# A change to a kernel

A Trainium2 kernel in raw Bass for eight cores. Each change is traced through the code before it is run; then its result is given, and at the end why.

## The inputs

From the reference program:

~~~python
kernel_name = 'mk_seq_postln_d1_jaxref_4096_a33fb0'
def setup_inputs(seed: int = 0):
    np.random.seed(seed)
    _w = jnp.asarray
    def _L0_attn_setup():
        import jax, jax.numpy as jnp
        import numpy as np
        BH = 32
        BW = 32
        key = jax.random.key(seed)
        k1, k2, k3, k4 = jax.random.split(key, 4)
        B, S, K, N = (2, 2048, 4096, 4096)
        data = jax.random.normal(k1, (B, S, K), dtype=jnp.float32)
        weight = jax.random.normal(k2, (N, K), dtype=jnp.float32) * 0.02
        bias = jax.random.normal(k3, (N,), dtype=jnp.float32) * 0.02
        Nb, Kb = (N // BH, K // BW)
        block_on = jax.random.uniform(k4, (Nb, Kb)) < 0.3
        mask = jnp.repeat(jnp.repeat(block_on, BH, axis=0), BW, axis=1).astype(jnp.int32)
        return {'data': data, 'mask': mask, 'weight': weight, 'bias': bias}
    _L0_attn_in = _L0_attn_setup()
    def _L0_ffn_setup():
        import jax, jax.numpy as jnp
        import numpy as np
        E = 8
        R = 16
        TOP_K = 2
        SCALING = 32.0 / 16.0
        D_IN = 4096
        D_OUT = 4096
        key = jax.random.key(seed)
        ks = jax.random.split(key, 6)
        x = jax.random.normal(ks[0], (4, 2048, D_IN), jnp.float32)
        Wb = jax.random.normal(ks[1], (D_OUT, D_IN), jnp.float32) * 0.02
        bias = jax.random.normal(ks[2], (D_OUT,), jnp.float32) * 0.02
        Wr = jax.random.normal(ks[3], (E, D_IN), jnp.float32) * 0.01
        A = jax.random.normal(ks[4], (E, R, D_IN), jnp.float32) * (1.0 / np.sqrt(D_IN))
        Bm = jax.random.normal(ks[5], (E, D_OUT, R), jnp.float32) * 0.01
        return {'x': x, 'Wb': Wb, 'bias': bias, 'Wr': Wr, 'A': A, 'Bm': Bm}
    _L0_ffn_in = _L0_ffn_setup()
    _d = {
        "L0_attn_data": _L0_attn_in["data"],
        "L0_attn_mask": _L0_attn_in["mask"],
        "L0_attn_weight": _L0_attn_in["weight"],
        "L0_attn_bias": _L0_attn_in["bias"],
        "L0_ffn_Wb": _L0_ffn_in["Wb"],
        "L0_ffn_bias": _L0_ffn_in["bias"],
        "L0_ffn_Wr": _L0_ffn_in["Wr"],
        "L0_ffn_A": _L0_ffn_in["A"],
        "L0_ffn_Bm": _L0_ffn_in["Bm"],
    }
    _x0 = _d["L0_attn_data"]
    _d["L0_attn_data"] = jax.random.normal(jax.random.fold_in(jax.random.key(seed), 1), (4, 4096, 4096), dtype=_x0.dtype)
    del _x0
    return _d
~~~

## The kernel

This version passes the check below.

~~~python
import contextlib
import numpy as np
import ml_dtypes
import concourse.bass as bass
import concourse.mybir as mybir
from concourse.bass_utils import run_bass_kernel_spmd
F32 = mybir.dt.float32
BF16 = mybir.dt.bfloat16
I32 = mybir.dt.int32
AX = mybir.AxisListType.X
ALU = mybir.AluOpType
AF = mybir.ActivationFunctionType
BF = ml_dtypes.bfloat16
D = 4096
KT = D // 128
T = 2048
TW = 512
NTC = T // TW
E = 8
R = 16
ER = E * R
EPS = 1e-5
NCORES = 8
NW = 4
WT = KT + 1
NB = 4
NST = 4
NXR = 4
NSQ = 2
NO = 4
GRP = 4
def make_units():
    u = [(0, n, tc) for tc in range(4) for n in range(GRP)]
    u += [(0, n, tc) for n in range(GRP, KT - GRP) for tc in range(4)]
    u += [(0, n, tc) for tc in range(4) for n in range(KT - GRP, KT)]
    u += [(1, n, tc) for tc in (0, 1) for n in range(GRP)]
    u += [(1, n, tc) for n in range(GRP, KT) for tc in (0, 1)]
    u += [(2, n, tc) for n in range(KT - GRP) for tc in (2, 3)]
    u += [(2, n, tc) for tc in (2, 3) for n in range(KT - GRP, KT)]
    return u
UNITS = make_units()
NO_OF = {u: i + 1 for i, u in enumerate(UNITS)}
L1_UNITS = 128
L2A_END = 192
NUNITS = len(UNITS)
def tile_no(ph, n):
    return ph * KT + n
LAST_OF_TILE = {}
for _i, (_ph, _n, _tc) in enumerate(UNITS):
    LAST_OF_TILE[tile_no(_ph, _n)] = _i + 1
def build_program():
    nc = bass.Bass("TRN2", target_bir_lowering=False,
                   dynamic_dma_scratch_size=8192)
    def dram_in(name, shape, dt=F32):
        return nc.dram_tensor(name, shape, dt, kind="ExternalInput").ap()
    xk = dram_in("xk", [NTC, 8, 128, 4 * TW])
    xr = dram_in("xr", [KT, NTC, 128, TW])
    mask = dram_in("mask", [KT, 128, 4096], I32)
    w0 = dram_in("w0", [KT, 128, KT * 128])
    wb = dram_in("wb", [KT, 128, WT * 128])
    ba = dram_in("ba", [128, KT])
    bf_ = dram_in("bf", [128, KT])
    wr = dram_in("wr", [128, KT * E])
    am = dram_in("am", [128, KT * ER])
    out = nc.dram_tensor("out", [NTC, KT, 128, TW], F32,
                         kind="ExternalOutput").ap()
    rdr = nc.dram_tensor("rdr", [NTC, KT, 128, TW], BF16, kind="Internal").ap()
    udr = nc.dram_tensor("udr", [2, KT, 128, TW], BF16, kind="Internal").ap()
    identc = nc.inline_tensor(np.eye(128, dtype=BF), name="identc").ap()
    onesc = nc.inline_tensor(np.ones((128, 128), dtype=np.float32),
                             name="onesc").ap()
    selm = np.zeros((128, E), dtype=np.float32)
    for j in range(4):
        selm[32 * j:32 * j + E] = np.eye(E, dtype=np.float32)
    selc = nc.inline_tensor(selm, name="selc").ap()
    with contextlib.ExitStack() as st:
        sem = lambda name: st.enter_context(nc.semaphore(name))
        sbuf = lambda name, shape, dt: st.enter_context(
            nc.sbuf_tensor(name, shape, dt))
        psum = lambda name: st.enter_context(
            nc.psum_tensor(name, [128, 512], F32))
        X = sbuf("X", [128, NTC * KT * TW], BF16)
        wt = [sbuf(f"wt{i}", [128, WT * 128], BF16) for i in range(NW)]
        ovA = sbuf("ovA", [128, 4096], BF16)
        ovB = sbuf("ovB", [128, 4096], BF16)
        mstg = [ovA[:, i * 2048:(i + 1) * 2048] for i in range(2)]
        at = ovA[:, :]
        ostg = [ovA[:, i * 1024:(i + 1) * 1024].bitcast(F32) for i in range(NO)]
        xres = [ovB[:, i * 1024:(i + 1) * 1024].bitcast(F32)
                for i in range(NXR)]
        g_t = ovB[:, 0:2048]
        wx = ovB[:, 2048:2560]
        wnx = ovB[:, 2560:3072]
        stg = [sbuf(f"stg{i}", [128, TW], BF16) for i in range(NST)]
        S1 = sbuf("S1", [128, T], F32)
        S2 = sbuf("S2", [128, T], F32)
        sq = [sbuf(f"sq{i}", [128, TW], F32) for i in range(NSQ)]
        tmp = sbuf("tmp", [128, 2 * TW], F32)
        rstd = sbuf("rstd", [128, TW], F32)
        nmr = sbuf("nmr", [128, TW], F32)
        lgT = sbuf("lgT", [128, TW], F32)
        ident = sbuf("ident", [128, 128], BF16)
        onesf = sbuf("onesf", [128, 128], F32)
        sel = sbuf("sel", [128, E], F32)
        bat = sbuf("bat", [128, KT], F32)
        bft = sbuf("bft", [128, KT], F32)
        wrt = sbuf("wrt", [128, KT * E + 24], BF16)
        bs = sbuf("bs", [128, 4], F32)
        q = sbuf("q", [128, 4], F32)
        m1 = sbuf("m1", [128, 4], F32)
        dlt = sbuf("dlt", [128, 4 * E], F32)
        exr = sbuf("exr", [128, 4 * E], F32)
        lm = sbuf("lm", [128, 4 * E], F32)
        m2 = sbuf("m2", [128, 4], F32)
        msk = sbuf("msk", [128, 4 * E], F32)
        wv = sbuf("wv", [128, 4 * E], F32)
        smr = sbuf("smr", [128, 4], F32)
        rsr = sbuf("rsr", [128, 4], F32)
        wn = sbuf("wn", [128, 4 * E], BF16)
        pm = [psum(f"pm{i}") for i in range(NB)]
        ph_ = psum("ph")
        plog = psum("plog")
        pstA = psum("pstA")
        pstB = psum("pstB")
        def xt(tc, kt):
            o = (tc * KT + kt) * TW
            return X[:, o:o + TW]
        def xpiece(tc, p):
            o = (tc * KT + 4 * p) * TW
            return X[:, o:o + 4 * TW]
        s_x = [[sem(f"s_x{tc}_{p}") for p in range(8)] for tc in range(NTC)]
        s_r = [[sem(f"s_r{tc}_{p}") for p in range(8)] for tc in range(NTC)]
        s_w = [sem(f"s_w{i}") for i in range(NW)]
        s_mask = [sem(f"s_mask{i}") for i in range(2)]
        s_xres = [sem(f"s_xres{i}") for i in range(NXR)]
        s_spill = [sem(f"s_spill{i}") for i in range(NST)]
        s_urel = [sem(f"s_urel{i}") for i in range(NST)]
        s_out = [sem(f"s_out{i}") for i in range(NO)]
        s_at = sem("s_at")
        s_wr = sem("s_wr")
        s_const = [sem(f"s_const{i}") for i in range(5)]
        s_zero = sem("s_zero")
        s_mred = sem("s_mred")
        s_wm = sem("s_wm")
        s_unit = sem("s_unit")
        s_evict = sem("s_evict")
        s_s1 = sem("s_s1")
        s_sq = sem("s_sq")
        s_s2 = sem("s_s2")
        s_st = sem("s_st")
        s_var = sem("s_var")
        s_ln = sem("s_ln")
        s_rstd = sem("s_rstd")
        s_x1 = sem("s_x1")
        s_h = sem("s_h")
        s_lg = sem("s_lg")
        s_lgc = sem("s_lgc")
        s_tok = sem("s_tok")
        s_dlt = sem("s_dlt")
        s_exp = sem("s_exp")
        s_wn = sem("s_wn")
        s_wexp = sem("s_wexp")
        s_wx = sem("s_wx")
        s_g = sem("s_g")
        s_fin = sem("s_fin")
        s_v = sem("s_v")
        block = st.enter_context(nc.Block())
        @block.gpsimd
        def _(g):
            def load_mask(n):
                for h in range(2):
                    k = 2 * n + h
                    if k >= 2:
                        g.wait_ge(s_mred, k - 1)
                    g.dma_start(mstg[h], mask[n, :, h * 2048:(h + 1) * 2048]
                                ).then_inc(s_mask[h], 16)
            def load_w(ph, n):
                i = tile_no(ph, n)
                if i >= NW:
                    g.wait_ge(s_unit, LAST_OF_TILE[i - NW])
                if ph == 0:
                    g.dma_start(wt[i % NW][:, 0:KT * 128], w0[n, :, :]
                                ).then_inc(s_w[i % NW], 16)
                else:
                    g.dma_start(wt[i % NW][:, :], wb[n, :, :]
                                ).then_inc(s_w[i % NW], 16)
            def load_x(tc, p):
                g.dma_start(xpiece(tc, p), xk[tc, p, :, :]
                            ).then_inc(s_x[tc][p], 16)
            load_mask(0)
            load_w(0, 0)
            for p in range(8):
                load_x(0, p)
            load_mask(1)
            load_w(0, 1)
            for p in range(4):
                load_x(1, p)
            load_mask(2)
            load_w(0, 2)
            for p in range(4, 8):
                load_x(1, p)
            load_mask(3)
            load_w(0, 3)
            for tc in (2, 3):
                for p in range(8):
                    load_x(tc, p)
            for n in range(GRP, KT):
                load_mask(n)
                load_w(0, n)
            g.wait_ge(s_mred, 2 * KT)
            g.dma_start(at, am).then_inc(s_at, 16)
            g.wait_ge(s_zero, 1)
            g.dma_start(wrt[:, 0:KT * E], wr).then_inc(s_wr, 16)
            for ph in (1, 2):
                for n in range(KT):
                    load_w(ph, n)
        @block.sync
        def _(sy):
            sy.dma_start(bat[:, :], ba).then_inc(s_const[0], 16)
            sy.dma_start(bft[:, :], bf_).then_inc(s_const[1], 16)
            sy.dma_start(ident[:, :], identc).then_inc(s_const[2], 16)
            sy.dma_start(onesf[:, :], onesc).then_inc(s_const[3], 16)
            sy.dma_start(sel[:, :], selc).then_inc(s_const[4], 16)
            def reload(tc):
                sy.wait_ge(s_unit, NO_OF[(0, KT - 1, tc)])
                for p in range(8):
                    for kt in range(4 * p, 4 * p + 4):
                        i = NO_OF[(0, kt, tc)] - 1
                        sy.wait_ge(s_spill[i % NST], 16 * (i // NST + 1))
                    sy.dma_start(
                        xpiece(tc, p).rearrange("p (k t) -> p k t", t=TW),
                        rdr[tc, 4 * p:4 * p + 4, :, :].transpose([1, 0, 2])
                    ).then_inc(s_r[tc][p], 16)
            for i in range(L1_UNITS):
                _ph, n, tc = UNITS[i]
                if i >= NXR:
                    sy.wait_ge(s_evict, i - NXR + 1)
                sy.dma_start(xres[i % NXR], xr[n, tc, :, :]
                             ).then_inc(s_xres[i % NXR], 16)
                for c in range(3):
                    if i + 1 - NXR == NO_OF[(0, KT - 1, c)]:
                        reload(c)
            reload(3)
            for k in range(64 + 64):
                if k < 64:
                    i = NO_OF[(1, k % KT, k // KT)] - 1
                    sy.wait_ge(s_spill[i % NST], 16 * (i // NST + 1))
                    if k >= NST:
                        sy.wait_ge(s_fin, k - NST + 1)
                    else:
                        sy.wait_ge(s_spill[k % NST], 16 * (L2A_END // NST))
                        sy.wait_ge(s_s1, L2A_END)
                        sy.wait_ge(s_sq, L2A_END)
                    sy.dma_start(stg[k % NST][:, :], udr[k // KT, k % KT, :, :]
                                 ).then_inc(s_urel[k % NST], 16)
                if k >= NST:
                    j = k - NST
                    sy.wait_ge(s_fin, j + 1)
                    sy.dma_start(out[j // KT, j % KT, :, :], ostg[j % NO]
                                 ).then_inc(s_out[j % NO], 16)
            for j in range(124, 128):
                sy.wait_ge(s_fin, j + 1)
                sy.dma_start(out[j // KT, j % KT, :, :], ostg[j % NO]
                             ).then_inc(s_out[j % NO], 16)
            for s in s_out:
                sy.wait_ge(s, 16 * 128 // NO)
        @block.tensor
        def _(t):
            def stats(k, tc):
                t.wait_ge(s_s1, NO_OF[(0, KT - 1, tc)] if k < 4 else
                          NO_OF[(1 if tc < 2 else 2, KT - 1, tc)])
                t.wait_ge(s_s2, NO_OF[(0, KT - 1, tc)] if k < 4 else
                          NO_OF[(1 if tc < 2 else 2, KT - 1, tc)])
                if k == 0:
                    t.wait_ge(s_const[3], 16)
                else:
                    t.wait_ge(s_var, k)
                t.matmul(pstA[:, :], onesf[:, :], S1[:, tc * TW:(tc + 1) * TW],
                         start=True, stop=True)
                t.matmul(pstB[:, :], onesf[:, :], S2[:, tc * TW:(tc + 1) * TW],
                         start=True, stop=True).then_inc(s_st, 1)
            def low_rank(tc):
                if tc == 0:
                    t.wait_ge(s_at, 16)
                    t.wait_ge(s_wr, 16)
                else:
                    t.wait_ge(s_g, tc)
                for kt in range(KT):
                    if kt % 2 == 0:
                        t.wait_ge(s_x1, tc * 16 + kt // 2 + 1)
                    mm = t.matmul(ph_[:, :], at[:, kt * ER:(kt + 1) * ER],
                                  xt(tc, kt), start=(kt == 0),
                                  stop=(kt == KT - 1))
                mm.then_inc(s_h, 1)
                for kt in range(KT):
                    j = kt % 4
                    mm = t.matmul(plog[32 * j:32 * j + 32, :],
                                  wrt[:, kt * E:kt * E + 32], xt(tc, kt),
                                  start=(kt < 4), stop=(kt >= KT - 4))
                mm.then_inc(s_lg, 1)
            def by_token(tc):
                if tc == 0:
                    t.wait_ge(s_const[4], 16)
                t.wait_ge(s_lgc, tc + 1)
                for b in range(4):
                    mm = t.matmul(pstA[:, b * E:(b + 1) * E],
                                  lgT[:, b * 128:(b + 1) * 128], sel[:, :],
                                  start=True, stop=True)
                mm.then_inc(s_tok, 1)
            def expand(tc):
                if tc == 0:
                    t.wait_ge(s_const[2], 16)
                t.wait_ge(s_wn, tc + 1)
                for b in range(4):
                    mm = t.matmul(plog[:, b * 128:(b + 1) * 128],
                                  wnx[:, b * ER:(b + 1) * ER], ident[:, :],
                                  start=True, stop=True)
                mm.then_inc(s_wexp, 1)
            for i, (ph, n, tc) in enumerate(UNITS):
                slot = tile_no(ph, n) % NW
                w = wt[slot]
                first = ph > 0 and n == 0
                if ph == 1 and n == 0:
                    low_rank(tc)
                if (ph, n, tc) == (2, 0, 2):
                    low_rank(2)
                    t.wait_ge(s_lgc, 3)
                if (ph, n, tc) == (2, 0, 3):
                    low_rank(3)
                if ph == 0:
                    t.wait_ge(s_wm, n + 1)
                else:
                    t.wait_ge(s_w[slot], 16 * (tile_no(ph, n) // NW + 1))
                if i >= NB:
                    t.wait_ge(s_evict, i - NB + 1)
                bank = pm[i % NB]
                for kt in range(KT):
                    if ph == 0 and n == 0 and kt % 4 == 0:
                        t.wait_ge(s_x[tc][kt // 4], 16)
                    mm = t.matmul(bank[:, :], w[:, kt * 128:(kt + 1) * 128],
                                  xt(tc, kt), start=(kt == 0),
                                  stop=(ph == 0 and kt == KT - 1))
                    if first and kt == 5:
                        by_token(tc)
                    if first and kt == 28:
                        expand(tc)
                if ph > 0:
                    if first:
                        t.wait_ge(s_g, tc + 1)
                    mm = t.matmul(bank[:, :], w[:, KT * 128:(KT + 1) * 128],
                                  g_t[:, tc * TW:(tc + 1) * TW],
                                  start=False, stop=True)
                mm.then_inc(s_unit, 1)
                no = i + 1
                if no == 117:
                    stats(0, 0)
                if no == 122:
                    stats(1, 1)
                if no == 135:
                    stats(2, 2)
                if no == 144:
                    stats(3, 3)
                if no == 195:
                    stats(4, 0)
                if no == 212:
                    stats(5, 1)
                if no == 253:
                    stats(6, 2)
            stats(7, 3)
        @block.vector
        def _(v):
            vn = [0]
            def step(inst):
                inst.then_inc(s_v, 1)
                vn[0] += 1
                v.wait_ge(s_v, vn[0])
            def mask_tile(n):
                for h in range(2):
                    v.wait_ge(s_mask[h], 16 * (n + 1))
                    v.tensor_reduce(
                        bs[:, 2 * h:2 * h + 2].unsqueeze(2),
                        mstg[h].rearrange("p (b e) -> p b e", e=1024),
                        AX, ALU.add).then_inc(s_mred, 1)
                v.wait_ge(s_mred, 2 * n + 2)
                step(v.tensor_scalar(q[:, :], bs[:, :], 0.0, None, ALU.is_gt))
                slot = n % NW
                v.wait_ge(s_w[slot], 16 * (n // NW + 1))
                w = wt[slot][:, 0:KT * 128].rearrange("p (k m) -> p k m", m=128)
                for b in range(4):
                    wsl = w[:, :, b * 32:(b + 1) * 32]
                    mm = v.tensor_scalar(wsl, wsl, q[:, b:b + 1], None, ALU.mult)
                    if b < 3:
                        mm.then_inc(s_v, 1)
                        vn[0] += 1
                    else:
                        v.wait_ge(s_v, vn[0])
                        mm.then_inc(s_wm, 1)
            def evict(i):
                ph, n, tc = UNITS[i]
                bank = pm[i % NB]
                v.wait_ge(s_unit, i + 1)
                if ph == 2:
                    dst = xt(tc - 2, n)
                else:
                    dst = stg[i % NST][:, :]
                    if i >= NST:
                        v.wait_ge(s_s1, i - NST + 1)
                        v.wait_ge(s_sq, i - NST + 1)
                        v.wait_ge(s_spill[i % NST], 16 * (i // NST))
                if ph == 0:
                    v.wait_ge(s_xres[i % NXR], 16 * (i // NXR + 1))
                    v.scalar_tensor_tensor(
                        dst, bank[:, :], bat[:, n:n + 1], xres[i % NXR],
                        ALU.add, ALU.add).then_inc(s_evict, 1)
                else:
                    v.scalar_tensor_tensor(
                        dst, bank[:, :], bft[:, n:n + 1], xt(tc, n),
                        ALU.add, ALU.add).then_inc(s_evict, 1)
                sl = slice(tc * TW, (tc + 1) * TW)
                v.wait_ge(s_evict, i + 1)
                v.wait_ge(s_s1, i)
                if n == 0:
                    v.tensor_copy(S1[:, sl], dst).then_inc(s_s1, 1)
                else:
                    v.tensor_tensor(S1[:, sl], S1[:, sl], dst,
                                    ALU.add).then_inc(s_s1, 1)
                v.wait_ge(s_sq, i + 1)
                v.wait_ge(s_s2, i)
                if n == 0:
                    v.tensor_copy(S2[:, sl], sq[i % NSQ][:, :]
                                  ).then_inc(s_s2, 1)
                else:
                    v.tensor_tensor(S2[:, sl], S2[:, sl], sq[i % NSQ][:, :],
                                    ALU.add).then_inc(s_s2, 1)
            def moments(k):
                v.wait_ge(s_st, k + 1)
                if k > 4:
                    v.wait_ge(s_fin, (k - 4) * KT)
                step(v.tensor_scalar(nmr[:, :], pstA[:, :], 1.0 / D, None,
                                     ALU.mult))
                step(v.tensor_tensor(tmp[:, 0:TW], nmr[:, :], nmr[:, :],
                                     ALU.mult))
                step(v.scalar_tensor_tensor(rstd[:, :], pstB[:, :], 1.0 / D,
                                            tmp[:, 0:TW], ALU.mult,
                                            ALU.subtract))
                v.tensor_scalar(rstd[:, :], rstd[:, :], 0.0, EPS,
                                ALU.max, ALU.add).then_inc(s_var, 1)
                v.wait_ge(s_rstd, k + 1)
                step(v.tensor_tensor(nmr[:, :], nmr[:, :], rstd[:, :],
                                     ALU.mult))
            def normalise(tc, p):
                if p % 2 == 0:
                    v.wait_ge(s_r[tc][p // 2], 16)
                o = (tc * KT + 2 * p) * TW
                xs = X[:, o:o + 2 * TW].rearrange("p (k t) -> p k t", t=TW)
                ts = tmp[:, :].rearrange("p (k t) -> p k t", t=TW)
                step(v.tensor_tensor(
                    ts, xs,
                    rstd[:, :].unsqueeze(1).broadcast_to([128, 2, TW]),
                    ALU.mult))
                v.tensor_tensor(
                    xs, ts, nmr[:, :].unsqueeze(1).broadcast_to([128, 2, TW]),
                    ALU.subtract).then_inc(s_x1, 1)
                v.wait_ge(s_x1, tc * 16 + p + 1)
            def copy_logits(tc):
                v.wait_ge(s_lg, tc + 1)
                if tc:
                    v.wait_ge(s_tok, tc)
                v.tensor_copy(lgT[:, :], plog[:, :]).then_inc(s_lgc, 1)
            def route(tc):
                v.wait_ge(s_tok, tc + 1)
                lg = pstA[:, 0:4 * E].rearrange("p (b e) -> p b e", e=E)
                d3 = dlt[:, :].rearrange("p (b e) -> p b e", e=E)
                lm3 = lm[:, :].rearrange("p (b e) -> p b e", e=E)
                wv3 = wv[:, :].rearrange("p (b e) -> p b e", e=E)
                wide = lambda a: a[:, :].unsqueeze(2).broadcast_to([128, 4, E])
                step(v.reduce_max(m1[:, :].unsqueeze(2), lg, axis=AX))
                v.tensor_tensor(d3, lg, wide(m1), ALU.subtract
                                ).then_inc(s_dlt, 1)
                v.wait_ge(s_dlt, tc + 1)
                step(v.tensor_scalar(lm[:, :], dlt[:, :], 0.0, -1e30,
                                     ALU.is_ge, ALU.mult))
                step(v.tensor_tensor(lm[:, :], lm[:, :], dlt[:, :], ALU.add))
                step(v.reduce_max(m2[:, :].unsqueeze(2), lm3, axis=AX))
                step(v.tensor_tensor(
                    msk[:, :].rearrange("p (b e) -> p b e", e=E), d3, wide(m2),
                    ALU.is_ge))
                v.wait_ge(s_exp, tc + 1)
                step(v.tensor_tensor(wv[:, :], exr[:, :], msk[:, :], ALU.mult))
                step(v.reduce_sum(smr[:, :].unsqueeze(2), wv3, axis=AX))
                step(v.reciprocal(rsr[:, :], smr[:, :]))
                step(v.scalar_tensor_tensor(
                    wn[:, :].rearrange("p (b e) -> p b e", e=E), wv3, 2.0,
                    wide(rsr), ALU.mult, ALU.mult))
                if tc:
                    v.wait_ge(s_wexp, tc)
                v.tensor_copy(
                    wnx.rearrange("p (c r) -> p c r", r=R),
                    wn[:, :].unsqueeze(2).broadcast_to([128, 4 * E, R])
                ).then_inc(s_wn, 1)
            def weigh(tc):
                v.wait_ge(s_wx, tc + 1)
                v.wait_ge(s_h, tc + 1)
                v.tensor_tensor(g_t[:, tc * TW:(tc + 1) * TW], ph_[:, :], wx,
                                ALU.mult).then_inc(s_g, 1)
            def final(j):
                tc, n = j // KT, j % KT
                if tc < 2:
                    v.wait_ge(s_urel[j % NST], 16 * (j // NST + 1))
                    src = stg[j % NST][:, :]
                else:
                    src = xt(tc - 2, n)
                if j == 0:
                    v.wait_ge(s_h, 4)
                if j >= NO:
                    v.wait_ge(s_out[j % NO], 16 * (j // NO))
                step(v.tensor_tensor(ostg[j % NO], src, rstd[:, :], ALU.mult))
                v.tensor_tensor(ostg[j % NO], ostg[j % NO], nmr[:, :],
                                ALU.subtract).then_inc(s_fin, 1)
            v.memset(wrt[:, KT * E:KT * E + 24], 0.0).then_inc(s_zero, 1)
            v.wait_ge(s_const[0], 16)
            v.wait_ge(s_const[1], 16)
            fin = 0
            for i, (ph, n, tc) in enumerate(UNITS):
                no = i + 1
                if ph == 0 and tc == 0 and n < GRP:
                    mask_tile(n)
                if ph > 0 and n == 0:
                    if ph == 1 and tc == 0:
                        normalise(1, 14)
                        normalise(1, 15)
                    copy_logits(tc)
                    route(tc)
                    weigh(tc)
                evict(i)
                if no <= 4 * (KT - GRP) - 2 and no >= 14 and (no + 2) % 4 == 0 \
                        and (no + 2) // 4 < KT - GRP:
                    mask_tile((no + 2) // 4)
                if no in (108, 110, 112, 114):
                    mask_tile(KT - GRP + (no - 108) // 2)
                if no == 117:
                    moments(0)
                if 118 <= no <= 123:
                    for p in range(3 * (no - 118), min(16, 3 * (no - 117))):
                        normalise(0, p)
                if no == 123:
                    moments(1)
                if 124 <= no <= 128:
                    for p in range(3 * (no - 124), min(14, 3 * (no - 123))):
                        normalise(1, p)
                if no == 135:
                    moments(2)
                if 136 <= no <= 143:
                    normalise(2, 2 * (no - 136))
                    normalise(2, 2 * (no - 136) + 1)
                if no == 144:
                    moments(3)
                if 145 <= no <= 152:
                    normalise(3, 2 * (no - 145))
                    normalise(3, 2 * (no - 145) + 1)
                if no == 195:
                    moments(4)
                if no == 212:
                    moments(5)
                if 196 <= no <= 211 or 213 <= no <= 228:
                    final(fin)
                    final(fin + 1)
                    fin += 2
                if no == 253:
                    moments(6)
                if 254 <= no <= 255:
                    for _ in range(4):
                        final(fin)
                        fin += 1
            while fin < 96:
                final(fin)
                fin += 1
            moments(7)
            while fin < 128:
                final(fin)
                fin += 1
        @block.scalar
        def _(sc):
            from concourse.hw_specs import get_activation_tables
            for idx, (nm, funcs) in enumerate(
                    get_activation_tables(nc.m.arch).items()):
                if nm == "natural_log_exp_and_others":
                    sc.add_instruction(mybir.InstLoadActFuncSet(
                        name=nc.get_next_instruction_name(),
                        act_func_set_id=idx, ins=[], outs=[]))
                    break
            def deviation(k):
                sc.wait_ge(s_var, k + 1)
                sc.activation(rstd[:, :], rstd[:, :], AF.Ln).then_inc(s_ln, 1)
                sc.wait_ge(s_ln, k + 1)
                sc.activation(rstd[:, :], rstd[:, :], AF.Exp, scale=-0.5
                              ).then_inc(s_rstd, 1)
            def exponentials(tc):
                sc.wait_ge(s_dlt, tc + 1)
                sc.activation(exr[:, :], dlt[:, :], AF.Exp).then_inc(s_exp, 1)
                sc.wait_ge(s_wexp, tc + 1)
                if tc:
                    sc.wait_ge(s_g, tc)
                sc.activation(wx, plog[:, :], AF.Copy).then_inc(s_wx, 1)
            for i, (ph, n, tc) in enumerate(UNITS):
                no = i + 1
                if ph > 0 and n == 0:
                    exponentials(tc)
                src = xt(tc - 2, n) if ph == 2 else stg[i % NST][:, :]
                sc.wait_ge(s_evict, no)
                if i >= NSQ:
                    sc.wait_ge(s_s2, i - NSQ + 1)
                sc.activation(sq[i % NSQ][:, :], src, AF.Square
                              ).then_inc(s_sq, 1)
                if ph == 0:
                    sc.dma_start(rdr[tc, n, :, :], src
                                 ).then_inc(s_spill[i % NST], 16)
                if ph == 1:
                    sc.dma_start(udr[tc, n, :, :], src
                                 ).then_inc(s_spill[i % NST], 16)
                if no in (117, 123, 135, 144, 195, 212, 253):
                    deviation((117, 123, 135, 144, 195, 212, 253).index(no))
            deviation(7)
    return nc
def kernel(L0_attn_data, L0_attn_mask, L0_attn_weight, L0_attn_bias,
           L0_ffn_Wb, L0_ffn_bias, L0_ffn_Wr, L0_ffn_A, L0_ffn_Bm):
    f32 = lambda a: np.asarray(a, dtype=np.float32)
    cont = np.ascontiguousarray
    x = f32(L0_attn_data).reshape(NCORES, NTC, TW, D)
    w0 = f32(L0_attn_weight).reshape(KT, 128, 128, 32).transpose(0, 2, 3, 1)
    mask = np.asarray(L0_attn_mask, dtype=np.int32).reshape(
        KT, 4, 32, 128, 32).transpose(0, 3, 1, 2, 4)
    wb = f32(L0_ffn_Wb).reshape(KT, 128, KT, 128).transpose(0, 3, 2, 1)
    bm = f32(L0_ffn_Bm).reshape(E, KT, 128, R).transpose(1, 0, 3, 2)
    wb = np.concatenate([wb, bm.reshape(KT, ER, 1, 128)], axis=2)
    common = {
        "mask": cont(mask.reshape(KT, 128, 4096)),
        "w0": cont(w0.reshape(KT, 128, KT * 128)),
        "wb": cont(wb.reshape(KT, 128, WT * 128)),
        "ba": cont(f32(L0_attn_bias).reshape(KT, 128).T),
        "bf": cont(f32(L0_ffn_bias).reshape(KT, 128).T),
        "wr": cont(f32(L0_ffn_Wr).reshape(E, KT, 128).transpose(2, 1, 0)
                   .reshape(128, KT * E)),
        "am": cont(f32(L0_ffn_A).reshape(ER, KT, 128).transpose(2, 1, 0)
                   .reshape(128, KT * ER)),
    }
    in_maps = []
    for c in range(NCORES):
        m = dict(common)
        xc = x[c]
        m["xk"] = cont(xc.reshape(NTC, TW, 128, 8, 4).transpose(0, 3, 2, 4, 1)
                       .reshape(NTC, 8, 128, 4 * TW))
        m["xr"] = cont(xc.reshape(NTC, TW, KT, 128).transpose(2, 0, 3, 1))
        in_maps.append(m)
    nc = build_program()
    res = run_bass_kernel_spmd(nc, in_maps, core_ids=list(range(NCORES)))
    shards = [np.asarray(r["out"]).transpose(0, 3, 1, 2).reshape(T, D)
              for r in res.results]
    full = np.concatenate(shards, axis=0)
    return full.reshape(L0_attn_data.shape[0], L0_attn_data.shape[1], D)
~~~

## The check

Each version is built for the chip and then run in the instruction-level simulator with its race detector on. The run must end, and the outputs must be finite and agree with the reference within bounds. A version can fail by a data race, a semaphore race, a deadlock, NaN or inf, wrong values, a read of memory that it has not written, or a refusal by the build. The simulator fills memory that was never written with NaN and refuses most reads of bytes that still belong to an earlier tile.

## Change 1, to the kernel above

~~~diff
--- before.py
+++ after.py
@@ -32,7 +32,8 @@
 def make_units():
     u = [(0, n, tc) for tc in range(4) for n in range(GRP)]
     u += [(0, n, tc) for n in range(GRP, KT - GRP) for tc in range(4)]
-    u += [(0, n, tc) for tc in range(4) for n in range(KT - GRP, KT)]
+    u += [(0, n, tc) for tc in (0, 1) for n in range(KT - GRP, KT)]
+    u += [(0, n, tc) for n in range(KT - GRP, KT) for tc in (2, 3)]
     u += [(1, n, tc) for tc in (0, 1) for n in range(GRP)]
     u += [(1, n, tc) for n in range(GRP, KT) for tc in (0, 1)]
     u += [(2, n, tc) for n in range(KT - GRP) for tc in (2, 3)]
@@ -41,6 +42,19 @@
 UNITS = make_units()
 NO_OF = {u: i + 1 for i, u in enumerate(UNITS)}
 L1_UNITS = 128
+STATS_AT = (117, 121, 135, 144, 195, 212, 253)
+SUM_AT = {4 * n - 4: n for n in range(GRP, KT - GRP)}
+SUM_AT.update({107: KT - 4, 109: KT - 3, 111: KT - 2, 113: KT - 1})
+CLEAR_AT = {4 * n - 2: n for n in range(GRP, KT - GRP)}
+CLEAR_AT.update({108: KT - 4, 110: KT - 3, 112: KT - 2, 114: KT - 1})
+LOW_RANK_AT = {165: 2, 172: 3}
+NORM_AT = {}
+for _p in range(16):
+    NORM_AT.setdefault(118 + _p // 2, []).append((0, _p))
+    NORM_AT.setdefault(136 + _p // 2, []).append((2, _p))
+    NORM_AT.setdefault(145 + _p // 2, []).append((3, _p))
+for _p in range(4):
+    NORM_AT.setdefault(126 + _p // 2, []).append((1, _p))
 L2A_END = 192
 NUNITS = len(UNITS)
 def tile_no(ph, n):
@@ -106,7 +120,7 @@
         bft = sbuf("bft", [128, KT], F32)
         wrt = sbuf("wrt", [128, KT * E + 24], BF16)
         bs = sbuf("bs", [128, 4], F32)
-        q = sbuf("q", [128, 4], F32)
+        q = [sbuf(f"q{i}", [128, 4], F32) for i in range(2)]
         m1 = sbuf("m1", [128, 4], F32)
         dlt = sbuf("dlt", [128, 4 * E], F32)
         exr = sbuf("exr", [128, 4 * E], F32)
@@ -316,17 +330,22 @@
                                   wnx[:, b * ER:(b + 1) * ER], ident[:, :],
                                   start=True, stop=True)
                 mm.then_inc(s_wexp, 1)
+            def lora(i):
+                ph, n, tc = UNITS[i]
+                w = wt[tile_no(ph, n) % NW]
+                t.matmul(pm[i % NB][:, :], w[:, KT * 128:(KT + 1) * 128],
+                         g_t[:, tc * TW:(tc + 1) * TW],
+                         start=False, stop=True).then_inc(s_unit, 1)
+            routed = None
             for i, (ph, n, tc) in enumerate(UNITS):
                 slot = tile_no(ph, n) % NW
                 w = wt[slot]
-                first = ph > 0 and n == 0
                 if ph == 1 and n == 0:
                     low_rank(tc)
-                if (ph, n, tc) == (2, 0, 2):
-                    low_rank(2)
-                    t.wait_ge(s_lgc, 3)
-                if (ph, n, tc) == (2, 0, 3):
-                    low_rank(3)
+                    routed = (tc, i)
+                if i in LOW_RANK_AT:
+                    low_rank(LOW_RANK_AT[i])
+                    routed = (LOW_RANK_AT[i], i)
                 if ph == 0:
                     t.wait_ge(s_wm, n + 1)
                 else:
@@ -340,32 +359,25 @@
                     mm = t.matmul(bank[:, :], w[:, kt * 128:(kt + 1) * 128],
                                   xt(tc, kt), start=(kt == 0),
                                   stop=(ph == 0 and kt == KT - 1))
-                    if first and kt == 5:
-                        by_token(tc)
-                    if first and kt == 28:
-                        expand(tc)
-                if ph > 0:
-                    if first:
+                    if routed and i == routed[1] and kt == 16:
+                        by_token(routed[0])
+                    if routed and i == routed[1] + 1 and kt == 8:
+                        expand(routed[0])
+                    if kt == 16 and i + 1 in STATS_AT:
+                        k = STATS_AT.index(i + 1)
+                        stats(k, k % 4)
+                if ph == 0:
+                    mm.then_inc(s_unit, 1)
+                elif ph == 1 and n == 0:
+                    pass
+                elif ph == 1 and n == 1 and routed[1] == i - 1:
+                    t.wait_ge(s_g, tc + 1)
+                    lora(i - 1)
+                    lora(i)
+                else:
+                    if (ph, n) == (2, 0):
                         t.wait_ge(s_g, tc + 1)
-                    mm = t.matmul(bank[:, :], w[:, KT * 128:(KT + 1) * 128],
-                                  g_t[:, tc * TW:(tc + 1) * TW],
-                                  start=False, stop=True)
-                mm.then_inc(s_unit, 1)
-                no = i + 1
-                if no == 117:
-                    stats(0, 0)
-                if no == 122:
-                    stats(1, 1)
-                if no == 135:
-                    stats(2, 2)
-                if no == 144:
-                    stats(3, 3)
-                if no == 195:
-                    stats(4, 0)
-                if no == 212:
-                    stats(5, 1)
-                if no == 253:
-                    stats(6, 2)
+                    lora(i)
             stats(7, 3)
         @block.vector
         def _(v):
@@ -374,7 +386,7 @@
                 inst.then_inc(s_v, 1)
                 vn[0] += 1
                 v.wait_ge(s_v, vn[0])
-            def mask_tile(n):
+            def sum_mask(n):
                 for h in range(2):
                     v.wait_ge(s_mask[h], 16 * (n + 1))
                     v.tensor_reduce(
@@ -382,13 +394,16 @@
                         mstg[h].rearrange("p (b e) -> p b e", e=1024),
                         AX, ALU.add).then_inc(s_mred, 1)
                 v.wait_ge(s_mred, 2 * n + 2)
-                step(v.tensor_scalar(q[:, :], bs[:, :], 0.0, None, ALU.is_gt))
+                step(v.tensor_scalar(q[n % 2][:, :], bs[:, :], 0.0, None,
+                                     ALU.is_gt))
+            def clear_weights(n):
                 slot = n % NW
                 v.wait_ge(s_w[slot], 16 * (n // NW + 1))
                 w = wt[slot][:, 0:KT * 128].rearrange("p (k m) -> p k m", m=128)
                 for b in range(4):
                     wsl = w[:, :, b * 32:(b + 1) * 32]
-                    mm = v.tensor_scalar(wsl, wsl, q[:, b:b + 1], None, ALU.mult)
+                    mm = v.tensor_scalar(wsl, wsl, q[n % 2][:, b:b + 1], None,
+                                         ALU.mult)
                     if b < 3:
                         mm.then_inc(s_v, 1)
                         vn[0] += 1
@@ -524,40 +539,40 @@
             for i, (ph, n, tc) in enumerate(UNITS):
                 no = i + 1
                 if ph == 0 and tc == 0 and n < GRP:
-                    mask_tile(n)
-                if ph > 0 and n == 0:
-                    if ph == 1 and tc == 0:
-                        normalise(1, 14)
-                        normalise(1, 15)
-                    copy_logits(tc)
-                    route(tc)
-                    weigh(tc)
+                    sum_mask(n)
+                    clear_weights(n)
+                if ph == 1 and n == 0 and tc == 0:
+                    for p in (4, 5, 6):
+                        normalise(1, p)
+                    copy_logits(0)
+                    normalise(1, 7)
+                    route(0)
+                    weigh(0)
+                if ph == 1 and n == 0 and tc == 1:
+                    copy_logits(1)
+                    route(1)
+                    weigh(1)
+                if i in LOW_RANK_AT:
+                    copy_logits(LOW_RANK_AT[i])
+                    route(LOW_RANK_AT[i])
+                    weigh(LOW_RANK_AT[i])
                 evict(i)
-                if no <= 4 * (KT - GRP) - 2 and no >= 14 and (no + 2) % 4 == 0 \
-                        and (no + 2) // 4 < KT - GRP:
-                    mask_tile((no + 2) // 4)
-                if no in (108, 110, 112, 114):
-                    mask_tile(KT - GRP + (no - 108) // 2)
-                if no == 117:
-                    moments(0)
-                if 118 <= no <= 123:
-                    for p in range(3 * (no - 118), min(16, 3 * (no - 117))):
-                        normalise(0, p)
-                if no == 123:
+                if no in SUM_AT:
+                    sum_mask(SUM_AT[no])
+                if no in CLEAR_AT:
+                    clear_weights(CLEAR_AT[no])
+                if no in STATS_AT and STATS_AT.index(no) in (0, 2, 3):
+                    moments(STATS_AT.index(no))
+                if no == 125:
+                    for q_ in NORM_AT[no]:
+                        normalise(*q_)
                     moments(1)
-                if 124 <= no <= 128:
-                    for p in range(3 * (no - 124), min(14, 3 * (no - 123))):
-                        normalise(1, p)
-                if no == 135:
-                    moments(2)
-                if 136 <= no <= 143:
-                    normalise(2, 2 * (no - 136))
-                    normalise(2, 2 * (no - 136) + 1)
-                if no == 144:
-                    moments(3)
-                if 145 <= no <= 152:
-                    normalise(3, 2 * (no - 145))
-                    normalise(3, 2 * (no - 145) + 1)
+                elif no in NORM_AT:
+                    for q_ in NORM_AT[no]:
+                        normalise(*q_)
+                if 129 <= no <= 132:
+                    normalise(1, 2 * (no - 129) + 8)
+                    normalise(1, 2 * (no - 129) + 9)
                 if no == 195:
                     moments(4)
                 if no == 212:
@@ -604,8 +619,10 @@
                 sc.activation(wx, plog[:, :], AF.Copy).then_inc(s_wx, 1)
             for i, (ph, n, tc) in enumerate(UNITS):
                 no = i + 1
-                if ph > 0 and n == 0:
+                if ph == 1 and n == 0:
                     exponentials(tc)
+                if i in LOW_RANK_AT:
+                    exponentials(LOW_RANK_AT[i])
                 src = xt(tc - 2, n) if ph == 2 else stg[i % NST][:, :]
                 sc.wait_ge(s_evict, no)
                 if i >= NSQ:
@@ -618,8 +635,10 @@
                 if ph == 1:
                     sc.dma_start(udr[tc, n, :, :], src
                                  ).then_inc(s_spill[i % NST], 16)
-                if no in (117, 123, 135, 144, 195, 212, 253):
-                    deviation((117, 123, 135, 144, 195, 212, 253).index(no))
+                if no in STATS_AT and no != 121:
+                    deviation(STATS_AT.index(no))
+                if no == 125:
+                    deviation(1)
             deviation(7)
     return nc
 def kernel(L0_attn_data, L0_attn_mask, L0_attn_weight, L0_attn_bias,
~~~

### Trace

**Step 1. The hunks in order.**
- `make_units`: the last phase 0 block becomes tc 0 and 1 tile-major (8 units), then n = 28..31 with tc 2 and 3 interleaved (8 units).
- New tables `STATS_AT`, `SUM_AT`, `CLEAR_AT`, `LOW_RANK_AT`, `NORM_AT`.
- `q` becomes two tiles of [128, 4] F32.
- Tensor: a `lora` helper issues the last matmul of a unit and increments `s_unit`. `by_token`, `expand` and `stats` move inside units; low_rank 2 and 3 move to i = 165 and 172.
- Vector: `mask_tile` is split into `sum_mask` and `clear_weights`; the order of moments, normalise and route changes.
- Scalar: `exponentials` follows `LOW_RANK_AT`, and `deviation(1)` moves to no 125.
- No hunk touches gpsimd or sync code.

**Step 2. Unit numbers.** i = 0..15 and 16..111 are as before. tc 0, n 28..31 is i 112..115; tc 1 is 116..119. Then (28,2) = 120, (28,3) = 121, up to (31,2) = 126 and (31,3) = 127. So `NO_OF[(0,31,tc)]` is 116, 120, 127, 128 for tc 0..3; before the change it was 116, 120, 124, 128. Phase 1 has tc 0 n 0..3 at i 128..131, tc 1 at 132..135, and pairs up to 191. Phase 2 begins at 192.

**Step 3. Mask split.** `SUM_AT` gives n = 4 at no 12 and n = 27 at 104, then 28..31 at 107, 109, 111, 113. `CLEAR_AT` gives 14, 106, then 108, 110, 112, 114. Does a unit need a tile before its clear? Unit i = 113 (n 29) needs `s_wm` 30, raised after evict no 110. Unit i = 115 (n 31) needs 32, raised after no 114, whose unit precedes it. Clear 31 needs tile 31, which waits for `LAST_OF_TILE[27]` = 112. No cycle. `q[n % 2]` is rewritten two tiles later, after evictions that wait on `s_unit` of matmuls which waited on `s_wm`. The order stays covered.

**Step 4. Weight slots at the phase change.** `LAST_OF_TILE` for tiles 28..31 is now 122, 124, 126, 128. `load_w(1, 0)` waits for 122, the last reader of tile 28. It reads the table, so it follows the new order.

**Step 5. Stats 0 and 1.** In unit no 117 at kt 16 the tensor queue waits for `s_s1` and `s_s2` at 116, which the vector reaches without unit 117. `moments(0)` runs after evict no 117. Stats 1 in unit 121 waits for 120 and `s_var` 1; both of `moments(0)`'s PSUM reads precede that increment. The vector takes `moments(1)` at 125, after normalise(0, 14) and (0, 15), and scalar runs `deviation(1)` at 125. The new values of rstd do not overtake the last tc 0 reader, since `normalise` ends with a wait on `s_x1`.

**Step 6. Normalise order for tc 0 and 1.** tc 0 takes p = 0..15 at no 118..125. tc 1 takes 0..3 at 126 and 127, then 4..7 before evict(128), then 8..15 at 129..132. `s_x1` rises 1..32 in the order that `tc * 16 + p + 1` expects. low_rank(1), before i = 132, needs 32, reached after evict(131). That holds.

**Step 7. Deferred lora.** Unit 128 leaves bank 0 open and unit 129 fills bank 1. by_token(0) runs in 128 at kt 16 and expand(0) in 129 at kt 8. Then `t.wait_ge(s_g, tc + 1)` precedes `lora(128)` and `lora(129)`. Does the vector need `s_unit` 129 before `s_g` 1? copy_logits(0), route(0) and weigh(0) come before `evict(128)`, and scalar's exponentials(0) before its wait for `s_evict` 129. Unit 129's bank wait is `s_evict` 126. The separate banks keep the start flags apart. No cycle. Units 132 and 133 repeat this for tc 1.

**Step 8. pstA around i = 134.** stats(2) runs in unit no 135 at kt 16. route(1) has read pstA before it raises `s_wn`, which expand(1) in unit 133 awaited. `s_s1` 127 and `s_var` 2 are available. The vector then reaches evict(134) and `moments(2)`.

**Step 9. Reloads on sync.** `normalise(2, p)` waits on `s_r[2][p // 2]`. Who increments it? Only `reload(2)`. The unaltered loop is `for i in range(L1_UNITS)` with `if i + 1 - NXR == NO_OF[(0, KT - 1, c)]: reload(c)`, where NXR = 4.
- c = 0: i + 1 - 4 = 116, so i = 119, issued.
- c = 1: 120, so i = 123, issued.
- c = 2: 127, so i = 130. The loop ends at i = 127, where the left side is 124. Before the change the constant was 124 and the last trip matched; now no trip does.

After the loop stands only `reload(3)`. No other line calls `reload`, so no DMA raises any of `s_r[2][0..7]`.

**Step 10. Following it.** reload(3) raises only `s_r[3]`. At no 136 `NORM_AT` holds (2, 0) and (2, 1). The vector executes `v.wait_ge(s_r[2][0], 16)` against a semaphore that stays at 0. It never reaches evict(136), so `s_evict` stops at 136. Tensor unit i = 140 wants `s_evict` 137, so the tensor queue stops. Scalar waits for 137 as well. Sync, in its k = 0 trip, waits for `s_spill[0]` at 16 * 48 and `s_s1` at 192, neither reachable. gpsimd waits for later units. Every queue is blocked.

**Step 11. Anything earlier?** Could a race come first in X? X of tc 2 is never rewritten before the stall. tc 0 is reloaded after `s_unit` 116 and tc 1 after 120, each past its last phase 0 reader. tc 3 is reloaded after 128. wx and g_t overlay xres in ovB; the vector writes g_t after evict(127), and scalar writes wx after `s_wexp`, which lies behind vector's `s_wn`. These are ordered.

**Step 12. Later places, briefly.** low_rank(2) at i = 165 would need `s_x1` 48 and low_rank(3) at 172 would need 64; the normalise calls at 136..152 would supply them, but the run stops at 136. The two `q` tiles add 16 bytes per partition. No new operand changes its kind of memory.

**Step 13. Weighing.** The missing reload(2) is certain on every schedule, since it follows from build-time loop arithmetic. The places before it close. The forecast is a hang in which the vector queue waits for ever on `s_r[2][0]` after unit 136.

Verdict before the run: it deadlocks (chance of passing: 2 in 100).

### Result

The version deadlocked.

~~~text
DeadlockException: Deadlock detected!
simulate(): machine quiescent with 5 timeline(s) still parked — deadlock:
  Core 0: DVE is stuck at I-12779 (EventSemaphore, just before kernel.py:472): s_r2_0 (Sem148) is 0 and must be >= 16. Nothing found on this core adds to it.
  Core 0: SP is stuck at I-779 (EventSemaphore, just before kernel.py:268): s_spill0 (Sem174) is 544 and must be >= 768. ACT I-15311 (DMACopy, kernel.py:636) would add 16, but comes 3 instructions after I-15308, where ACT is stuck; 13 more instructions would add to it.
  Core 0: PL is stuck at I-288 (EventSemaphore, just before kernel.py:199): s_unit (Sem196) is 140 and must be >= 142. PE I-6276 (Matmult, kernel.py:336) would add 1, but comes 33 instructions after I-6243, where PE is stuck; 115 more instructions would add to it.
  Core 0: PE is stuck at I-6243 (EventSemaphore, just before kernel.py:359): s_evict (Sem197) is 136 and must be >= 137. DVE I-12792 (TensorScalarPtr, kernel.py:431) would add 1, but comes 13 instructions after I-12779, where DVE is stuck; 119 more instructions would add to it.
  Core 0: ACT is stuck at I-15308 (EventSemaphore, just before kernel.py:630): s_evict (Sem197) is 136 and must be >= 137. DVE I-12792 (TensorScalarPtr, kernel.py:431) would add 1, but comes 13 instructions after I-12779, where DVE is stuck; 119 more instructions would add to it.
~~~

## Trying a fix

Step 9 found this fault. The message's s_r2_0 at 0, with nothing that adds to it, is the uncalled reload(2): its constant is now 127, while the loop's comparison ends at 124. The parked waits for s_evict 137, s_unit 142 and s_spill0 768 follow from it.

~~~diff
--- before.py
+++ after.py
@@ -252,7 +252,8 @@
                 sy.dma_start(xres[i % NXR], xr[n, tc, :, :]
                              ).then_inc(s_xres[i % NXR], 16)
-                for c in range(3):
+                for c in range(2):
                     if i + 1 - NXR == NO_OF[(0, KT - 1, c)]:
                         reload(c)
+            reload(2)
             reload(3)
             for k in range(64 + 64):
~~~

reload(2) now runs once, after the last xres load; it waits for s_unit 127, the last phase 0 reader of tc 2, and for the spills of its own tiles. All of these are due before unit 136, so s_r[2] fills. The loop still issues reloads 0 and 1. What remains is code the stall hid: low_rank at 165 and 172, and the late stats. Their waits on s_x1, s_g, s_lgc and s_var recount without a cycle, so a pass is likely. Chance of passing: 90 in 100.

The patched version passed the check.

The run confirms that the added call `reload(2)`, eight DMAs behind `s_unit` 127 and the spills of tc 2, lets the program end without a race, and that the low-rank and statistics code behind the stall passes too; the patched version was not run on a chip. The patch cures the fault and keeps the whole new unit order. It adds no wait beyond those inside `reload`. `range(2)` only drops a comparison that could not match.

## Why change 1 failed

Step 9 has the cause right. The rule: a call emitted under a build-time equality exists only if some trip meets it, and here a match needs `NO_OF[(0, KT - 1, c)]` at most `L1_UNITS - NXR` = 124. The old order gave tc 2 exactly that limit.

A chip would hang too: by the code nothing raises that semaphore, and the Trainium skill's page "Debugging Trainium Hangs" lists unsatisfiable semaphore waits as a cause (not run).

The trace in hindsight. The forecast was right. Step 9 decided it, and step 10's stopping point agrees with the message. The 544 that step 10 left uncomputed is 34 spills, i = 0 to 132 in steps of 4.

Step 1 has two false phrases. Of "`by_token`, `expand` and `stats` move inside units" only `stats` is true: the other two already ran inside the `kt` loop, at 5 and 28, and only change place there. The other is "tc 0 and 1 tile-major (8 units)": `for tc in (0, 1) for n in range(KT - GRP, KT)` puts tc outermost. Step 2 numbers those units correctly.

Step 3 gives a false reason for the last two `q` rewrites. `sum_mask(30)` at no 111 rewrites the tile that `clear_weights(28)` read at no 108, but the first unit of tile 28 is i = 112. `sum_mask(31)` at no 113 likewise precedes the eviction of i = 113, the first unit of tile 29. No eviction before these rewrites waits on a matmul that needed those clears. What orders them is the vector queue itself, whose evictions in between wait for their own later results. The step's conclusion stands.

The failing run supports the conclusions of steps 3 to 8 and 11 up to the stall, as no race was reported before it. The places after no 136 in step 12 are settled only by the patched version, which passed.

To carry over. When a change reorders a unit table, recompute every build-time equality test against it in the unchanged queues, and check that each matching trip still lies inside its loop, since a missed match can silently remove the only increments of a semaphore.
